# A change to a kernel

A Trainium2 kernel in raw Bass. Each change is traced through the code before it is run; then its result is given, and at the end why.

## The inputs

From the reference program:

~~~python
kernel_name = 'mk_xattn_ffn_d1_seqx_r4_ae64a7'
~~~

The reference program's inputs, by name, type and shape:

~~~text
x: float32 [4, 512, 512]
ctx_1024: float32 [4, 512, 256]
L0_xattn_in_proj_w: float32 [512, 256]
L0_xattn_conv_w: float32 [512, 1, 4]
L0_xattn_conv_b: float32 [512]
L0_xattn_x_proj_w: float32 [48, 512]
L0_xattn_dt_proj_w: float32 [512, 16]
L0_xattn_dt_proj_b: float32 [512]
L0_xattn_A_log: float32 [512, 16]
L0_xattn_D: float32 [512]
L0_ffn_factors: float32 [8, 512, 512]
L0_ffn_bias: float32 [512]
~~~

## The kernel

This version passes the check below. Parts that the changes do not touch are left out, as marked.

~~~python
from contextlib import ExitStack
import concourse.bass as bass
from concourse import mybir
ALU = mybir.AluOpType
ACT = mybir.ActivationFunctionType
F32 = mybir.dt.float32
U32 = mybir.dt.uint32
P = 128
BATCH, L, DM = 4, 512, 256
DI, N, TAPS, RANK = 512, 16, 4, 16
KB = DI // P
CB = DM // P
FR = 8
PAIRS = N // 2
STEPS = BATCH * KB
EPS = 1e-5
# ... lines 17 to 20 left out
def build(nc, x, ctxT, w_inT, channel, x_projT, dt_wT, factors, bias, out):
    bc_dram = nc.dram_tensor("bc_scratch", (BATCH, 2 * N, L), F32, kind="Internal").ap()
    with ExitStack() as ctx:
        def sb(name, shape, dt=F32):
            return ctx.enter_context(nc.sbuf_tensor(name, shape, dt))
        def ps(name, shape):
            return ctx.enter_context(nc.psum_tensor(name, shape, F32))
        def sem(name):
            return ctx.enter_context(nc.semaphore(name))
        ident = sb("ident", [P, P])
        diag_d = sb("diag_d", [P, KB, P])
        ones_row = sb("ones_row", [P, P])
        bias_row = sb("bias_row", [P, DI])
        w_in = sb("w_in", [P, CB, DI])
        chan = sb("chan", [P, KB, TAPS + 2 + N])
        cw = chan[:, :, 0:TAPS]
        cb = chan[:, :, TAPS]
        dsk = chan[:, :, TAPS + 1]
        a_log = chan[:, :, TAPS + 2:]
        w_x = sb("w_x", [P, KB, 2 * N + BC_ROW])
        w_dt = sb("w_dt", [P, DI])
        a_neg = sb("a_neg", [P, KB, N])
        fsum = sb("fsum", [P, KB, DI])
        ctx_sb = sb("ctx_sb", [P, CB, L])
        x1 = sb("x1", [P, BATCH * KB * DI])
        b_rep = sb("b_rep", [P, PAIRS, 2, L])
        c_rep = sb("c_rep", [P, PAIRS, 2, L])
        bc = sb("bc", [2 * N + BC_ROW, L])
        dt_low = sb("dt_low", [P, L])
        u = sb("u", [P, 2, KB, L])
# ... lines 51 to 60 stand in the diff
        m_dt = sb("m_dt", [P, L], mybir.dt.uint8)
        dt = sb("dt", [P, 2, L])
        dtu = sb("dtu", [P, 2, L])
        dbu = sb("dbu", [P, 2, 2, L])
        h = sb("h", [P, H_RING, 2, L])
# ... lines 66 to 74 stand in the diff
        y = ps("y", [P, L])
        work0 = ps("work0", [P, L])
        work1 = ps("work1", [P, L])
        work2 = ps("work2", [P, L])
        w_in_landed, w_x_landed, w_dt_landed, bias_landed, ch_landed = (
            sem(f"{n}_landed") for n in ("w_in", "w_x", "w_dt", "bias", "ch"))
        ctx_landed = sem("ctx_landed")
        x_landed = sem("x_landed")
# ... lines 83 to 85 left out
        da_zero = sem("da_zero")
        diag_ready = sem("diag_ready")
        a_exp = sem("a_exp")
        a_ready = sem("a_ready")
        f_landed = sem("f_landed")
        f_scaled = sem("f_scaled")
# ... lines 92 to 101 stand in the diff
        bc_stored = sem("bc_stored")
        b_landed = [sem(f"b_landed{j}") for j in range(PAIRS)]
        c_landed = [sem(f"c_landed{j}") for j in range(PAIRS)]
        d_mm, d_abs, d_exp, d_ln, d_sq, d_poly, d_mask, d_sel, d_dt, d_dtu = (
            sem(f"d_{n}") for n in ("mm", "abs", "exp", "ln", "sq", "poly", "mask", "sel", "dt", "dtu"))
        y_init = sem("y_init")
        exp_done = sem("exp_done")
        mulb = sem("mulb")
        scanned = sem("scanned")
        mulc = sem("mulc")
        summed = sem("summed")
# ... lines 113 to 123 stand in the diff
        @block.sync
        def _(sp):
            sp.dma_start(ctx_sb[:], ctxT[:, 0, :].rearrange("(c p) l -> p c l", p=P)).then_inc(ctx_landed, 16)
            sp.dma_start(w_in[:], w_inT.rearrange("(c p) e -> p c e", p=P)).then_inc(w_in_landed, 16)
            sp.dma_start(chan[:], channel.rearrange("(k p) t -> p k t", p=P)).then_inc(ch_landed, 16)
            sp.dma_start(w_x[:], x_projT.rearrange("(k p) e -> p k e", p=P)).then_inc(w_x_landed, 16)
# ... lines 130 to 137 left out
            def spread_bc(b):
# ... lines 139 to 143 left out
                for j in range(PAIRS):
                    if b > 0:
                        sp.wait_ge(mulb, b * (KB * PAIRS) - PAIRS + j + 1)
                    sp.dma_start(b_rep[:, j].rearrange("p i l -> p (i l)"),
                                 rows[:, 2 * j * L:(2 * j + 2) * L].to_broadcast([P, 2 * L])).then_inc(b_landed[j], 16)
                    if b > 0:
                        sp.wait_ge(mulc, b * (KB * PAIRS) - PAIRS + j + 1)
                    sp.dma_start(c_rep[:, j].rearrange("p i l -> p (i l)"),
# ... lines 152 to 164 stand in the diff
                    store(b - 2, KB - 1)
                if b >= 1:
                    store(b - 1, 0)
                if b + 2 < BATCH:
                    sp.wait_ge(in_mm, (b + 2) * KB)
                    sp.wait_ge(ctx_landed, (b + 2) * 16)
# ... lines 171 to 183 left out
        def _(pe):
            def in_proj(bank, k):
                for c in range(CB):
                    mm = pe.matmul(bank[:], w_in[:, c, k * P:(k + 1) * P], ctx_sb[:, c, :],
                                   start=(c == 0), stop=(c == CB - 1))
                mm.then_inc(in_mm, 1)
            def x_proj(ub, ks):
                for k in ks:
                    mm = pe.matmul(work2[0:2 * N + BC_ROW, :], w_x[:, k, :], u[:, ub % 2, k, :], start=(k == 0),
                                   stop=(k == KB - 1))
                if KB - 1 in ks:
                    mm.then_inc(x_mm, 1)
            def dt_proj(k):
                pe.matmul(work2[:], w_dt[:, k * P:(k + 1) * P], dt_low[:], start=True, stop=True).then_inc(d_mm, 1)
# ... lines 198 to 215 stand in the diff
                    mm = pe.matmul(y[:], ident[:], h[:, j % H_RING, i, :], start=False,
                                   stop=(j == PAIRS - 1 and i == 1))
# ... lines 218 to 268 stand in the diff
            for k in range(KB):
                pe.wait_ge(u_done, k + 1)
                x_proj(0, [k])
            pe.wait_ge(w_dt_landed, 16)
            pe.wait_ge(bc_evac, 1)
# ... lines 274 to 276 left out
            pe.wait_ge(diag_ready, KB)
            pe.wait_ge(conv, 3 * KB)
            for s in range(STEPS):
                if s == KB + 1:
# ... lines 281 to 340 stand in the diff
                    act.wait_ge(bc_stored, b * 16)
                    act.wait_ge(d_mm, b * KB)
                act.activation(bc[BC_ROW:BC_ROW + 2 * N, :], work2[BC_ROW:BC_ROW + 2 * N, :], ACT.Copy
                               ).then_inc(bc_evac, 1)
                act.activation(dt_low[0:RANK, :], work2[0:RANK, :], ACT.Copy).then_inc(dtl_evac, 1)
# ... lines 346 to 350 left out
            def d_exp_(n):
                act.wait_ge(d_abs, n + 1)
                act.activation(e_dt[:], e_dt[:], ACT.Exp, scale=-1.0).then_inc(d_exp, 1)
            def d_ln_(n):
                act.wait_ge(d_exp, n + 1)
# ... lines 356 to 373 stand in the diff
                    act.wait_ge(t_ffn, t)
                act.activation(xnT[:].rearrange("p k l -> p (k l)"), work1[:], ACT.Copy).then_inc(t_xnT, 1)
            def decay(s, k, j, i):
                act.activation(dA[:, j % 2, i, 1:L], dt[:, k % 2, 1:L], ACT.Exp,
                               scale=a_neg[:, k, 2 * j + i:2 * j + i + 1]).then_inc(exp_done, 1)
            def step(s):
# ... lines 380 to 538 stand in the diff
                dve.wait_ge(mulb, s * PAIRS + j + 1)
                if s * PAIRS + j >= H_RING:
                    dve.wait_ge(summed, s * PAIRS + j + 1 - H_RING)
                dve.tensor_tensor_scan(h[:, j % H_RING].rearrange("p i l -> p (i l)"),
                                       dA[:, j % 2].rearrange("p i l -> p (i l)"),
                                       dbu[:, j % 2].rearrange("p i l -> p (i l)"), 0.0, ALU.mult, ALU.add
                                       ).then_inc(scanned, 1)
            def times_c(b, s, j):
                dve.wait_ge(scanned, s * PAIRS + j + 1)
                dve.wait_ge(c_landed[j], (b + 1) * 16)
# ... lines 549 to 612 stand in the diff
            dve.memset(w_dt[:], 0.0)
            dve.memset(bias_row[:], 0.0)
# ... lines 615 to 656 stand in the diff
                pool.tensor_tensor(dtu[:, k % 2, :], dt[:, k % 2, :], u[:, n // KB % 2, k, :], ALU.mult).then_inc(d_dtu, 1)
            def times_b(b, s, k, j):
                pool.wait_ge(b_landed[j], (b + 1) * 16)
                if s * PAIRS + j >= 2:
                    pool.wait_ge(scanned, s * PAIRS + j - 1)
                pool.tensor_tensor(dbu[:, j % 2], b_rep[:, j],
                                   dtu[:, k % 2, :].unsqueeze(1).to_broadcast([P, 2, L]), ALU.mult).then_inc(mulb, 1)
            def load_factor(r):
                src = factors[r].rearrange("(k p) e -> p k e", p=P)
                if r == 0:
                    pool.dma_start(fsum[:], src).then_inc(f_landed, 16)
                else:
                    pool.wait_ge(f_landed, r * 16)
# ... lines 670 to 698 stand in the diff
    import concourse.bacc as bacc
    from concourse.bass_utils import run_bass_kernel_spmd
    a = {n: np.asarray(v) for n, v in inputs.items()}
    f32 = np.float32
    xp = np.zeros((DI, BC_ROW + 2 * N), f32)
# ... lines 704 to 724 left out
~~~

## The check

Each version is built for the chip and then run in the instruction-level simulator with its race detector on. The run must end, and the outputs must be finite and agree with the reference within bounds. A version can fail by a data race, a semaphore race, a deadlock, NaN or inf, wrong values, a read of memory that it has not written, or a refusal by the build. The simulator fills memory that was never written with NaN and refuses most reads of bytes that still belong to an earlier tile. The race detector takes semaphore waits and drains, with what follows from them, as order. Queue order serves between TensorE's matmuls and transposes, except in the row-tile case below; on another engine it does not order a compute instruction's write after an earlier compute instruction's read, whatever the distance. It also counts as data races, when nothing orders them, two engines on one PSUM bank and 32-partition quadrant, reads included; two matmuls from different row tiles of one tiling mode into one bank and quadrant; and two Pool instructions in which different Q7 cores both read or both write the same 16 partitions, the cores being counted from each operand's start partition. A wait on an engine's compute instruction covers its earlier compute instructions. Most reads of SBUF or PSUM bytes last written under another tensor's name are refused, padding included.

## Change 1, to the kernel above

~~~diff
--- before.py
+++ after.py
@@ -51,10 +51,11 @@
         acc = sb("acc", [P, 2, L])
         ut = sb("ut", [P, 2, L])
         gate = sb("gate", [P, KB, L])
+        ur = sb("ur", [P, L])
         gt = sb("gt", [P, 2, L])
-        g_stat = sb("g_stat", [P, 6])
-        g_mv = sb("g_mv", [P, 2])
-        g_r = sb("g_r", [P, 6])
+        g_stat = sb("g_stat", [P, KB, 6])
+        g_mv = sb("g_mv", [P, KB, 2])
+        g_r = sb("g_r", [P, 3, KB])
         e_dt = sb("e_dt", [P, L])
         l_dt = sb("l_dt", [P, L])
         q_dt = sb("q_dt", [P, L])
@@ -66,9 +67,9 @@
         yg = sb("yg", [P, L])
         xn = sb("xn", [P, DI])
         xnT = sb("xnT", [P, KB, P])
-        t_stat = sb("t_stat", [P, 6])
-        t_mv = sb("t_mv", [P, 2])
-        t_r = sb("t_r", [P, 6])
+        t_stat = sb("t_stat", [P, KB, 6])
+        t_mv = sb("t_mv", [P, KB, 2])
+        t_r = sb("t_r", [P, 3, KB])
         cols = sb("cols", [P, 2])
         eps_col, sq_col = cols[:, 0:1], cols[:, 1:2]
         dA = ps("dA", [P, 2, 2, L])
@@ -92,10 +93,12 @@
         in_mm = sem("in_mm")
         tap = sem("tap")
         conv = sem("conv")
-        u_abs, u_exp, u_ln, u_arg, u_sig, u_done = (sem(f"u_{n}") for n in ("abs", "exp", "ln", "arg", "sig", "done"))
-        g_bn, g_aggr, g_lnv, g_expv, g_newton, g_zn = (
-            sem(f"g_{n}") for n in ("bn", "aggr", "lnv", "expv", "newton", "zn"))
-        g_abs, g_exp, g_ln, g_arg, g_sig, g_done = (sem(f"g_{n}") for n in ("abs", "exp", "ln", "arg", "sig", "done"))
+        u_abs, u_exp, u_relu, u_ln, u_arg, u_sig, u_done = (
+            sem(f"u_{n}") for n in ("abs", "exp", "relu", "ln", "arg", "sig", "done"))
+        g_bn, g_aggr, g_lnv, g_expv, g_nb, g_zn, g_exp, g_ln, g_sig, g_done = (
+            sem(f"g_{n}") for n in ("bn", "aggr", "lnv", "expv", "nb", "zn", "exp", "ln", "sig", "done"))
+        f_bn, f_aggr, f_lnv, f_expv, f_nb, f_zn, f_exp, f_ln, f_sig, f_done = (
+            sem(f"f_{n}") for n in ("bn", "aggr", "lnv", "expv", "nb", "zn", "exp", "ln", "sig", "done"))
         x_mm = sem("x_mm")
         bc_evac = sem("bc_evac")
         dtl_evac = sem("dtl_evac")
@@ -113,11 +116,20 @@
         gated = sem("gated")
         y_turned = sem("y_turned")
         x1_added = sem("x1_added")
-        t_bn, t_aggr, t_lnv, t_expv, t_newton, t_xn, t_turned, t_xnT, t_ffn, t_final = (
-            sem(f"t_{n}") for n in ("bn", "aggr", "lnv", "expv", "newton", "xn", "turned", "xnT", "ffn", "final"))
+        t_bn, t_aggr, t_lnv, t_expv, t_nb, t_xn, t_turned, t_xnT, t_ffn, t_final = (
+            sem(f"t_{n}") for n in ("bn", "aggr", "lnv", "expv", "nb", "xn", "turned", "xnT", "ffn", "final"))
+        z_bn, z_aggr, z_lnv, z_expv, z_nb, z_xn, z_turned, z_xnT, z_ffn, z_final = (
+            sem(f"z_{n}") for n in ("bn", "aggr", "lnv", "expv", "nb", "xn", "turned", "xnT", "ffn", "final"))
         out_stored = sem("out_stored")
         def x1_block(b, k):
             return x1[:, bass.ds(b * (KB * DI) + k * DI, DI)]
+        acc_of = lambda n: h[:, n, 0, :] if n < KB else acc[:, n % 2, :]
+        ut_of = lambda n: h[:, n, 1, :] if n < KB else ut[:, n % 2, :]
+        first_banks = [work0, work1, work2, y]
+        z_turn_bank = [dA[:, i // 2, i % 2, :] for i in range(KB)]
+        z_ffn_bank = [work2, work0, work1, y]
+        first_gates = gate[:, 0:KB - 1, :].rearrange("p k l -> p (k l)")
+        first_gt = x1[:, (BATCH - 1) * KB * DI:(BATCH * KB - 1) * DI]
         def x1_columns(b, k):
             return x1[:, bass.ds(b * (KB * DI), KB * DI)].rearrange("p (t d) -> p t d", t=KB)[:, :, k * P:(k + 1) * P]
         block = ctx.enter_context(nc.Block())
@@ -152,13 +164,18 @@
                                  rows[:, (N + 2 * j) * L:(N + 2 * j + 2) * L].to_broadcast([P, 2 * L])
                                  ).then_inc(c_landed[j], 16)
             def store(b, k):
-                sp.wait_ge(t_final, b * KB + k + 1)
+                if b < BATCH - 1:
+                    sp.wait_ge(t_final, b * KB + k + 1)
+                else:
+                    sp.wait_ge(z_final, k + 1)
                 sp.dma_start(out[bass.ds(b, 1), k * P:(k + 1) * P, :].rearrange("b p d -> (b p) d"),
                              x1_block(b, k)).then_inc(out_stored, 16)
             spread_bc(0)
             for b in range(BATCH):
                 if b + 1 < BATCH:
                     sp.wait_ge(x_landed, (b + 1) * 16)
+                    if b + 2 == BATCH:
+                        sp.wait_ge(f_done, 1)
                     sp.dma_start(x1[:, (b + 1) * KB * DI:(b + 2) * KB * DI].rearrange("p (t d) -> p t d", t=KB),
                                  x[b + 1].rearrange("(t p) d -> p t d", p=P)).then_inc(x_landed, 16)
                 if b >= 2:
@@ -198,18 +215,20 @@
             def turn_y(s):
                 pe.wait_ge(gated, s + 1)
                 for t in range(KB):
-                    tr = pe.transpose(work1[:, t * P:(t + 1) * P], yg[:, t * P:(t + 1) * P], ident[:])
+                    tr = pe.transpose(work0[:, t * P:(t + 1) * P], yg[:, t * P:(t + 1) * P], ident[:])
                 tr.then_inc(y_turned, 1)
             def turn_xn(t):
                 pe.wait_ge(t_xn, t + 1)
                 for k in range(KB):
                     tr = pe.transpose(work1[:, k * P:(k + 1) * P], xn[:, k * P:(k + 1) * P], ident[:])
                 tr.then_inc(t_turned, 1)
-            def last_layer(t):
-                pe.wait_ge(t_xnT, t + 1)
-                for k in range(KB):
+            def last_layer(t, half):
+                if half == 0:
+                    pe.wait_ge(t_xnT, t + 1)
+                for k in (0, 1) if half == 0 else (2, 3):
                     pe.matmul(work1[:], xnT[:, k, :], fsum[:, k, :], start=(k == 0), stop=False)
-                pe.matmul(work1[:], ones_row[:], bias_row[:], start=False, stop=True).then_inc(t_ffn, 1)
+                if half == 1:
+                    pe.matmul(work1[:], ones_row[:], bias_row[:], start=False, stop=True).then_inc(t_ffn, 1)
             def state_sum(s, j):
                 pe.wait_ge(mulc, s * PAIRS + j + 1)
                 for i in range(2):
@@ -218,51 +237,59 @@
                 mm.then_inc(summed, 1)
             def step(s):
                 b, k = divmod(s, KB)
+                nu, nt = s + KB + 2, s - KB
+                turns = k == KB - 1 and b + 1 < BATCH
                 for j in range(PAIRS):
-                    if j == 0:
-                        if k == KB - 1 and b < BATCH - 1:
-                            pe.wait_ge(u_done, s + KB - 2)
-                            pe.wait_ge(d_dt, s + 1)
-                            x_proj(b + 1, range(KB - 1))
-                            pe.wait_ge(u_done, s + KB + 1)
-                            x_proj(b + 1, [KB - 1])
-                        if s + 5 < STEPS:
-                            pe.wait_ge(ctx_landed, ((s + 5) // KB + 1) * 16)
-                            pe.wait_ge(conv, (s + 5) * 3)
-                            in_proj(work0, (s + 5) % KB)
+                    if j == 0 and turns:
+                        pe.wait_ge(u_done, s + KB - 2)
+                        pe.wait_ge(d_dt, s + 1)
+                        x_proj(b + 1, (0, 1))
                     if j == 1:
                         pe.wait_ge(u_done, s + 1)
                         if s > 0:
                             pe.wait_ge(gated, s)
                         pe.matmul(y[:], diag_d[:, k, :], u[:, b % 2, k, :], start=True, stop=False
                                   ).then_inc(y_init, 1)
-                    if j == 2 and s >= KB + 1:
-                        last_layer(s - KB - 1)
-                    if j == 3 and s + 1 < STEPS:
-                        if k == KB - 1:
-                            pe.wait_ge(bc_evac, b + 2)
-                            pe.wait_ge(dtl_evac, b + 2)
+                        if turns:
+                            pe.wait_ge(u_done, s + KB + 1)
+                            x_proj(b + 1, (2, 3))
+                    if j == 2 and s > 0:
+                        pe.wait_ge(conv, min(s + KB + 2, STEPS) * 3)
+                        turn_y(s - 1)
+                    if j == 3:
+                        if s + 1 < STEPS:
+                            if k == KB - 1:
+                                pe.wait_ge(bc_evac, b + 2)
+                                pe.wait_ge(dtl_evac, b + 2)
+                            else:
+                                pe.wait_ge(d_dt, s + 1)
+                            dt_proj((k + 1) % KB)
+                        if nt >= 1:
+                            last_layer(nt - 1, 0)
+                    if j == 4 and nt >= 1:
+                        last_layer(nt - 1, 1)
+                    if j == 5 and nu < STEPS:
+                        pe.wait_ge(ctx_landed, (nu // KB + 1) * 16)
+                        if s > 0:
+                            pe.wait_ge(x1_added, s)
                         else:
-                            pe.wait_ge(d_dt, s + 1)
-                        dt_proj((k + 1) % KB)
-                    if j == 4 and s > 0:
-                        if s >= KB + 1:
-                            pe.wait_ge(t_final, s - KB)
-                        turn_y(s - 1)
+                            pe.wait_ge(conv, KB * 3 + 3)
+                        in_proj(work0, nu % KB)
                     if j > 0:
                         state_sum(s, j - 1)
-                if s >= KB:
-                    pe.wait_ge(x1_added, s)
-                    turn_xn(s - KB)
+                if nt >= 0:
+                    if nt >= 1:
+                        pe.wait_ge(t_final, nt)
+                    turn_xn(nt)
                 state_sum(s, PAIRS - 1)
-            banks = [work0, work1, work2, y]
             pe.wait_ge(ctx_landed, 16)
             pe.wait_ge(w_in_landed, 16)
             for k in range(KB):
-                in_proj(banks[k], k)
+                in_proj(first_banks[k], k)
             pe.wait_ge(ctx_landed, 32)
-            pe.wait_ge(conv, 3)
+            pe.wait_ge(conv, 6)
             in_proj(work0, 0)
+            in_proj(work1, 1)
             pe.wait_ge(w_x_landed, 16)
             pe.wait_ge(pads_ready, 1)
             pe.wait_ge(conv, 9)
@@ -281,60 +308,71 @@
                     pe.wait_ge(f_scaled, 1)
                     pe.wait_ge(bias_landed, 16)
                 step(s)
-            last_layer(STEPS - KB - 1)
+            last_layer(STEPS - KB - 1, 0)
+            last_layer(STEPS - KB - 1, 1)
+            turn_y(STEPS - 1)
+            pe.wait_ge(scanned, STEPS * PAIRS)
+            for i in range(KB):
+                pe.wait_ge(z_xn, i + 1)
+                for k in range(KB):
+                    tr = pe.transpose(z_turn_bank[i][:, k * P:(k + 1) * P], h[:, i, 0, k * P:(k + 1) * P], ident[:])
+                tr.then_inc(z_turned, 1)
+            pe.wait_ge(x1_added, STEPS)
             pe.wait_ge(t_final, STEPS - KB)
-            turn_y(STEPS - 1)
-            for t in range(STEPS - KB, STEPS):
-                if t == STEPS - KB:
-                    pe.wait_ge(x1_added, STEPS)
-                else:
-                    pe.wait_ge(t_final, t)
-                turn_xn(t)
-                last_layer(t)
+            for i in range(KB):
+                pe.wait_ge(z_xnT, i + 1)
+                for k in range(KB):
+                    pe.matmul(z_ffn_bank[i][:], h[:, i, 1, k * P:(k + 1) * P], fsum[:, k, :], start=(k == 0), stop=False)
+                pe.matmul(z_ffn_bank[i][:], ones_row[:], bias_row[:], start=False, stop=True).then_inc(z_ffn, 1)
         @block.scalar
         def _(act):
             def conv_tap(bank, n, k):
                 act.wait_ge(in_mm, n + 1)
-                if n >= 2:
+                if n >= KB + 2:
                     act.wait_ge(u_done, n - 1)
-                act.activation(acc[:, k % 2, :], bank[:], ACT.Identity, bias=cb[:, k:k + 1],
+                act.activation(acc_of(n), bank[:], ACT.Identity, bias=cb[:, k:k + 1],
                                scale=cw[:, k, TAPS - 1:TAPS]).then_inc(tap, 1)
-            def u_abs_(n, k):
+            def u_abs_(n):
                 act.wait_ge(conv, n * 3 + 3)
-                act.activation(ut[:, k % 2, :], acc[:, k % 2, :], ACT.Abs).then_inc(u_abs, 1)
-            def u_exp_(n, k):
+                act.activation(ut_of(n), acc_of(n), ACT.Abs).then_inc(u_abs, 1)
+            def u_exp_(n):
                 act.wait_ge(u_abs, n + 1)
-                act.activation(ut[:, k % 2, :], ut[:, k % 2, :], ACT.Exp, scale=-1.0).then_inc(u_exp, 1)
-            def u_ln_(n, k):
+                act.activation(ut_of(n), ut_of(n), ACT.Exp, scale=-1.0).then_inc(u_exp, 1)
+            def u_relu_(n):
+                if n > 0:
+                    act.wait_ge(u_arg, n)
+                act.activation(ur[:], acc_of(n), ACT.Relu, scale=-1.0).then_inc(u_relu, 1)
+            def u_ln_(n):
                 act.wait_ge(u_exp, n + 1)
-                act.activation(ut[:, k % 2, :], ut[:, k % 2, :], ACT.Ln, bias=1.0).then_inc(u_ln, 1)
-            def u_sig_(n, k):
+                act.activation(ut_of(n), ut_of(n), ACT.Ln, bias=1.0).then_inc(u_ln, 1)
+            def u_sig_(n):
                 act.wait_ge(u_arg, n + 1)
-                act.activation(ut[:, k % 2, :], ut[:, k % 2, :], ACT.Exp).then_inc(u_sig, 1)
-            def g_lnv_(n):
-                act.wait_ge(g_aggr, n + 1)
-                act.activation(g_r[:, 0:1], g_mv[:, 1:2], ACT.Ln, bias=eps_col).then_inc(g_lnv, 1)
-            def g_expv_(n):
-                act.wait_ge(g_lnv, n + 1)
-                act.activation(g_r[:, 1:2], g_r[:, 0:1], ACT.Exp, scale=-0.5).then_inc(g_expv, 1)
-            def g_zn_(b, k, n):
-                act.wait_ge(g_newton, n * 4 + 4)
-                act.activation(gate[:, k, :], x1_block(b, k), ACT.Identity, bias=g_r[:, 5:6],
-                               scale=g_r[:, 4:5]).then_inc(g_zn, 1)
-            def g_abs_(n, k):
-                act.wait_ge(g_zn, n + 1)
-                if n >= 2:
-                    act.wait_ge(g_done, n - 1)
-                act.activation(gt[:, k % 2, :], gate[:, k, :], ACT.Abs).then_inc(g_abs, 1)
-            def g_exp_(n, k):
-                act.wait_ge(g_abs, n + 1)
-                act.activation(gt[:, k % 2, :], gt[:, k % 2, :], ACT.Exp, scale=-1.0).then_inc(g_exp, 1)
-            def g_ln_(n, k):
-                act.wait_ge(g_exp, n + 1)
-                act.activation(gt[:, k % 2, :], gt[:, k % 2, :], ACT.Ln, bias=1.0).then_inc(g_ln, 1)
-            def g_sig_(n, k):
-                act.wait_ge(g_arg, n + 1)
-                act.activation(gt[:, k % 2, :], gt[:, k % 2, :], ACT.Exp).then_inc(g_sig, 1)
+                act.activation(ut_of(n), ut_of(n), ACT.Exp, scale=-1.0).then_inc(u_sig, 1)
+            def lnv(r, mv, ks, after, n, done):
+                act.wait_ge(after, n)
+                act.activation(r[:, 0, ks], mv[:, ks, 1], ACT.Ln, bias=eps_col).then_inc(done, 1)
+            def expv(r, ks, after, n, done):
+                act.wait_ge(after, n)
+                act.activation(r[:, 1, ks], r[:, 0, ks], ACT.Exp, scale=-0.5).then_inc(done, 1)
+            def norm(dst, b, k, r, done):
+                act.activation(dst, x1_block(b, k), ACT.Identity, bias=r[:, 2, k:k + 1],
+                               scale=r[:, 1, k:k + 1]).then_inc(done, 1)
+            def g_zn_(n):
+                if n >= KB:
+                    act.wait_ge(gated, n - KB + 1)
+                act.wait_ge(g_nb, n - 2)
+                norm(gate[:, n % KB, :], n // KB, n % KB, g_r, g_zn)
+            def g_exp_(n):
+                act.wait_ge(g_zn, n - 2)
+                if n >= 5:
+                    act.wait_ge(g_done, n - 4)
+                act.activation(gt[:, n % 2, :], gate[:, n % KB, :], ACT.Exp, scale=-1.0).then_inc(g_exp, 1)
+            def g_ln_(n):
+                act.wait_ge(g_exp, n - 2)
+                act.activation(gt[:, n % 2, :], gt[:, n % 2, :], ACT.Ln, bias=1.0).then_inc(g_ln, 1)
+            def g_sig_(n):
+                act.wait_ge(g_ln, n - 2)
+                act.activation(gt[:, n % 2, :], gt[:, n % 2, :], ACT.Exp, scale=-1.0).then_inc(g_sig, 1)
             def x_evac(b):
                 act.wait_ge(x_mm, b + 1)
                 if b > 0:
@@ -356,18 +394,11 @@
                 act.activation(l_dt[:], e_dt[:], ACT.Ln, bias=1.0).then_inc(d_ln, 1)
             def d_sq_(n):
                 act.activation(q_dt[:], e_dt[:], ACT.Square, scale=SQ_SCALE, bias=sq_col).then_inc(d_sq, 1)
-            def t_lnv_(t):
-                act.wait_ge(t_aggr, t + 1)
-                act.activation(t_r[:, 0:1], t_mv[:, 1:2], ACT.Ln, bias=eps_col).then_inc(t_lnv, 1)
-            def t_expv_(t):
-                act.wait_ge(t_lnv, t + 1)
-                act.activation(t_r[:, 1:2], t_r[:, 0:1], ACT.Exp, scale=-0.5).then_inc(t_expv, 1)
-            def t_xn_(b, k, t):
-                act.wait_ge(t_newton, t * 4 + 4)
+            def t_xn_(t):
+                act.wait_ge(t_nb, t + 1)
                 if t > 0:
                     act.wait_ge(t_turned, t)
-                act.activation(xn[:], x1_block(b, k), ACT.Identity, bias=t_r[:, 5:6], scale=t_r[:, 4:5]
-                               ).then_inc(t_xn, 1)
+                norm(xn[:], t // KB, t % KB, t_r, t_xn)
             def t_xnT_(t):
                 act.wait_ge(t_turned, t + 1)
                 if t > 0:
@@ -380,159 +411,153 @@
                 b, k = divmod(s, KB)
                 nu, ng, nt = s + KB + 1, s + KB - 1, s - KB
                 is_u, is_g, is_t, is_d = nu < STEPS, ng < STEPS, nt >= 0, s + 1 < STEPS
-                g_ends = 1 <= s and ng - 1 < STEPS
                 for j in range(PAIRS):
-                    if j == 2:
-                        if nt >= 1:
-                            t_xnT_(nt - 1)
-                        if is_g:
-                            g_lnv_(ng)
-                        if g_ends:
-                            g_sig_(ng - 1, (ng - 1) % KB)
-                    if j == 3 and k == KB - 1 and is_d:
-                        x_evac(b + 1)
-                    if j == 4 and is_u:
-                        u_abs_(nu, nu % KB)
+                    if j == 2 and is_u:
+                        u_exp_(nu)
+                    if j == 3:
+                        if k == KB - 1 and is_d:
+                            x_evac(b + 1)
+                        if is_u:
+                            u_relu_(nu)
+                            u_ln_(nu)
+                    if j == 4 and is_g:
+                        expv(g_r, slice(ng % KB, ng % KB + 1), g_lnv, ng - 2, g_expv)
                     if j == 5:
                         if is_u:
-                            u_ln_(nu, nu % KB)
+                            u_sig_(nu)
                         if is_d:
                             d_abs_(s + 1)
                     if j == 6 and is_d:
                         d_ln_(s + 1)
                         d_sq_(s + 1)
-                    if j == 7:
-                        if is_u:
-                            u_sig_(nu, nu % KB)
-                        if is_g:
-                            g_abs_(ng, ng % KB)
+                    if j == 7 and is_g:
+                        g_zn_(ng)
                     if s * PAIRS + j >= 2:
                         act.wait_ge(scanned, s * PAIRS + j - 1)
                     decay(s, k, j, 0)
-                    if j == 2:
-                        if is_g:
-                            g_expv_(ng)
-                        if is_u:
-                            conv_tap(work0, nu, nu % KB)
-                    if j == 4 and is_u:
-                        u_exp_(nu, nu % KB)
-                    if j == 5 and is_d:
-                        d_exp_(s + 1)
-                    if j == 6 and is_g:
-                        if s > 0:
-                            act.wait_ge(gated, s)
-                        g_zn_(ng // KB, ng % KB, ng)
-                    if j == 7 and is_t:
-                        t_lnv_(nt)
-                        t_expv_(nt)
+                    if j == 1 and is_u:
+                        u_abs_(nu)
+                    if j == 2 and nt >= 1:
+                        t_xnT_(nt - 1)
+                    if j == 3 and is_g:
+                        lnv(g_r, g_mv, slice(ng % KB, ng % KB + 1), g_aggr, ng - 2, g_lnv)
+                    if j == 5:
+                        if is_d:
+                            d_exp_(s + 1)
+                        if is_t:
+                            lnv(t_r, t_mv, slice(k, k + 1), t_aggr, nt + 1, t_lnv)
+                    if j == 6:
+                        if is_t:
+                            expv(t_r, slice(k, k + 1), t_lnv, nt + 1, t_expv)
+                        if nu + 1 < STEPS:
+                            conv_tap(work0, nu + 1, (nu + 1) % KB)
+                    if j == 7 and is_g:
+                        g_exp_(ng)
                     decay(s, k, j, 1)
+                    if s == 0 and j == 1:
+                        act.wait_ge(f_zn, 3)
+                        act.activation(first_gt, first_gates, ACT.Exp, scale=-1.0).then_inc(f_exp, 1)
+                    if s == 0 and j == 3:
+                        act.wait_ge(f_exp, 1)
+                        act.activation(first_gt, first_gt, ACT.Ln, bias=1.0).then_inc(f_ln, 1)
+                    if s == 0 and j == 5:
+                        act.wait_ge(f_ln, 1)
+                        act.activation(first_gt, first_gt, ACT.Exp, scale=-1.0).then_inc(f_sig, 1)
                     if j == 4 and s == 2:
                         act.wait_ge(f_landed, FR * 16)
                         act.activation(fsum[:], fsum[:], ACT.Copy, scale=FR ** -0.5).then_inc(f_scaled, 1)
                 if is_g:
-                    g_exp_(ng, ng % KB)
-                    g_ln_(ng, ng % KB)
+                    g_ln_(ng)
+                    g_sig_(ng)
                 if is_t:
-                    t_xn_(nt // KB, nt % KB, nt)
+                    t_xn_(nt)
             act.preload_act_table_set("natural_log_exp_and_others")
-            banks = [work0, work1, work2, y]
             act.wait_ge(ch_landed, 16)
             act.wait_ge(pads_ready, 1)
+            act.activation(a_neg[:], a_log, ACT.Exp).then_inc(a_exp, 1)
+            act.wait_ge(a_exp, 1)
+            act.activation(a_neg[:], a_neg[:], ACT.Copy, scale=-1.0).then_inc(a_ready, 1)
             for k in range(KB):
-                conv_tap(banks[k], k, k)
-                u_abs_(k, k)
-                u_exp_(k, k)
-                u_ln_(k, k)
-                u_sig_(k, k)
+                conv_tap(first_banks[k], k, k)
+                if k == 1:
+                    u_abs_(0)
+                    u_exp_(0)
+                    u_relu_(0)
+                    u_ln_(0)
+            for k in range(1, KB):
+                u_abs_(k)
+                u_exp_(k)
+                u_relu_(k)
+                u_ln_(k)
+                u_sig_(k - 1)
+            conv_tap(work0, KB, 0)
+            conv_tap(work1, KB + 1, 1)
+            u_sig_(KB - 1)
+            act.wait_ge(x_landed, 16)
+            lnv(g_r, g_mv, slice(0, 3), f_aggr, 3, f_lnv)
+            expv(g_r, slice(0, 3), f_lnv, 1, f_expv)
+            act.wait_ge(f_nb, 1)
+            for k in range(KB - 1):
+                norm(gate[:, k, :], 0, k, g_r, f_zn)
             x_evac(0)
+            u_abs_(KB)
+            u_exp_(KB)
             d_abs_(0)
             d_exp_(0)
             d_ln_(0)
             d_sq_(0)
-            act.activation(a_neg[:], a_log, ACT.Exp).then_inc(a_exp, 1)
-            act.wait_ge(a_exp, 1)
-            act.activation(a_neg[:], a_neg[:], ACT.Copy, scale=-1.0).then_inc(a_ready, 1)
-            act.wait_ge(x_landed, 16)
-            for k in range(KB - 1):
-                g_lnv_(k)
-                g_expv_(k)
-                g_zn_(0, k, k)
-                g_abs_(k, k)
-                g_exp_(k, k)
-                g_ln_(k, k)
-                g_sig_(k, k)
-            conv_tap(work0, KB, 0)
-            u_abs_(KB, 0)
-            u_exp_(KB, 0)
-            u_ln_(KB, 0)
-            u_sig_(KB, 0)
+            u_relu_(KB)
+            u_ln_(KB)
             act.wait_ge(a_ready, 1)
             act.wait_ge(da_zero, 1)
             for s in range(STEPS):
                 act.wait_ge(d_dt, s + 1)
+                if s == 0:
+                    u_sig_(KB)
                 step(s)
             t_xnT_(STEPS - KB - 1)
-            for k in range(KB):
-                t = STEPS - KB + k
-                t_lnv_(t)
-                t_expv_(t)
-                t_xn_(BATCH - 1, k, t)
-                t_xnT_(t)
+            lnv(t_r, t_mv, slice(0, KB), z_aggr, KB, z_lnv)
+            expv(t_r, slice(0, KB), z_lnv, 1, z_expv)
+            act.wait_ge(z_nb, 1)
+            act.wait_ge(summed, STEPS * PAIRS)
+            for i in range(KB):
+                norm(h[:, i, 0, :], BATCH - 1, i, t_r, z_xn)
         @block.vector
         def _(dve):
-            def conv_rest(bank, n, k):
-                for i in range(1, TAPS):
-                    if i == 1:
-                        dve.wait_ge(tap, n + 1)
-                    else:
-                        dve.wait_ge(conv, n * 3 + i - 1)
-                    dve.scalar_tensor_tensor(out=acc[:, k % 2, i:L], in0=bank[:, 0:L - i],
-                                             scalar=cw[:, k, TAPS - 1 - i:TAPS - i], in1=acc[:, k % 2, i:L],
-                                             op0=ALU.mult, op1=ALU.add).then_inc(conv, 1)
-            def u_arg_(n, k):
-                dve.wait_ge(u_ln, n + 1)
-                dve.scalar_tensor_tensor(out=ut[:, k % 2, :], in0=acc[:, k % 2, :], scalar=0.0, in1=ut[:, k % 2, :],
-                                         op0=ALU.min, op1=ALU.subtract).then_inc(u_arg, 1)
-            def g_stats(b, k, n):
-                if n > 0:
-                    dve.wait_ge(g_zn, n)
-                dve.bn_stats(g_stat[:], x1_block(b, k)).then_inc(g_bn, 1)
-                dve.wait_ge(g_bn, n + 1)
-                dve.bn_aggr(g_mv[:], g_stat[:]).then_inc(g_aggr, 1)
-            def refine(r, mv, done, n):
-                dve.scalar_tensor_tensor(out=r[:, 2:3], in0=mv[:, 1:2], scalar=EPS, in1=r[:, 1:2],
-                                         op0=ALU.add, op1=ALU.mult).then_inc(done, 1)
-                dve.wait_ge(done, n * 4 + 1)
-                dve.scalar_tensor_tensor(out=r[:, 3:4], in0=r[:, 2:3], scalar=-0.5, in1=r[:, 1:2],
+            def conv_part(bank, n, k, i):
+                if i == 1:
+                    dve.wait_ge(tap, n + 1)
+                else:
+                    dve.wait_ge(conv, n * 3 + i - 1)
+                dve.scalar_tensor_tensor(out=acc_of(n)[:, i:L], in0=bank[:, 0:L - i],
+                                         scalar=cw[:, k, TAPS - 1 - i:TAPS - i], in1=acc_of(n)[:, i:L],
+                                         op0=ALU.mult, op1=ALU.add).then_inc(conv, 1)
+            def stats(stat, b, k, done):
+                dve.bn_stats(stat[:, k, :], x1_block(b, k)).then_inc(done, 1)
+            def aggr(mv, stat, k, after, n, done):
+                dve.wait_ge(after, n)
+                dve.bn_aggr(mv[:, k, :], stat[:, k, :]).then_inc(done, 1)
+            def shift(r, mv, ks, after, n, done):
+                dve.wait_ge(after, n)
+                dve.scalar_tensor_tensor(out=r[:, 2, ks], in0=mv[:, ks, 0], scalar=-1.0, in1=r[:, 1, ks],
                                          op0=ALU.mult, op1=ALU.mult).then_inc(done, 1)
-                dve.wait_ge(done, n * 4 + 2)
-                dve.scalar_tensor_tensor(out=r[:, 4:5], in0=r[:, 3:4], scalar=1.5, in1=r[:, 1:2],
-                                         op0=ALU.add, op1=ALU.mult).then_inc(done, 1)
-                dve.wait_ge(done, n * 4 + 3)
-                dve.scalar_tensor_tensor(out=r[:, 5:6], in0=mv[:, 0:1], scalar=-1.0, in1=r[:, 4:5],
-                                         op0=ALU.mult, op1=ALU.mult).then_inc(done, 1)
-            def g_refine(n):
-                dve.wait_ge(g_expv, n + 1)
-                refine(g_r, g_mv, g_newton, n)
-            def g_arg_(n, k):
-                dve.wait_ge(g_ln, n + 1)
-                dve.scalar_tensor_tensor(out=gt[:, k % 2, :], in0=gate[:, k, :], scalar=0.0, in1=gt[:, k % 2, :],
-                                         op0=ALU.min, op1=ALU.subtract).then_inc(g_arg, 1)
-            def softplus(n, k):
+            def softplus_parts(n):
                 dve.wait_ge(d_exp, n + 1)
                 dve.tensor_scalar(m_dt[:], e_dt[:], POLY_BELOW, None, ALU.is_ge).then_inc(d_mask, 1)
                 dve.wait_ge(d_sq, n + 1)
                 dve.scalar_tensor_tensor(out=q_dt[:], in0=q_dt[:], scalar=13.0 / 16.0, in1=e_dt[:],
                                          op0=ALU.add, op1=ALU.mult).then_inc(d_poly, 1)
+            def softplus_select(n):
                 dve.wait_ge(d_ln, n + 1)
                 dve.wait_ge(d_mask, n + 1)
                 dve.wait_ge(d_poly, n + 1)
                 dve.copy_predicated(q_dt[:], m_dt[:], l_dt[:]).then_inc(d_sel, 1)
+            def softplus_sum(n):
                 dve.wait_ge(d_sel, n + 1)
                 if n >= 2:
                     dve.wait_ge(exp_done, (n - 1) * (2 * PAIRS))
                     dve.wait_ge(d_dtu, n - 1)
-                dve.scalar_tensor_tensor(out=dt[:, k % 2, :], in0=work2[:], scalar=0.0, in1=q_dt[:],
+                dve.scalar_tensor_tensor(out=dt[:, n % 2, :], in0=work2[:], scalar=0.0, in1=q_dt[:],
                                          op0=ALU.max, op1=ALU.add).then_inc(d_dt, 1)
             def scan(s, j):
                 dve.wait_ge(exp_done, (s * PAIRS + j) * 2 + 2)
@@ -549,64 +574,66 @@
                 dve.tensor_tensor(h[:, j % H_RING], h[:, j % H_RING], c_rep[:, j], ALU.mult).then_inc(mulc, 1)
             def gate_y(s):
                 dve.wait_ge(summed, (s + 1) * PAIRS)
-                dve.wait_ge(g_done, s + 1)
+                if s < KB - 1:
+                    dve.wait_ge(f_done, 1)
+                else:
+                    dve.wait_ge(g_done, s - KB + 2)
                 if s > 0:
                     dve.wait_ge(y_turned, s)
                 dve.tensor_tensor(yg[:], y[:], gate[:, s % KB, :], ALU.mult).then_inc(gated, 1)
             def add_x1(s):
                 b, k = divmod(s, KB)
                 dve.wait_ge(y_turned, s + 1)
-                dve.wait_ge(g_zn, (b + 1) * KB)
-                dve.tensor_tensor(x1_columns(b, k), work1[:].rearrange("p (t d) -> p t d", t=KB),
+                dve.wait_ge(g_zn, b * KB + 1)
+                dve.tensor_tensor(x1_columns(b, k), work0[:].rearrange("p (t d) -> p t d", t=KB),
                                   x1_columns(b, k), ALU.add).then_inc(x1_added, 1)
-            def t_stats(b, k, t):
-                dve.wait_ge(x1_added, (b + 1) * KB)
-                if t > 0:
-                    dve.wait_ge(t_xn, t)
-                dve.bn_stats(t_stat[:], x1_block(b, k)).then_inc(t_bn, 1)
-                dve.wait_ge(t_bn, t + 1)
-                dve.bn_aggr(t_mv[:], t_stat[:]).then_inc(t_aggr, 1)
-            def t_refine(t):
-                dve.wait_ge(t_expv, t + 1)
-                refine(t_r, t_mv, t_newton, t)
-            def t_final_(b, k, t):
+            def t_final_(t):
                 dve.wait_ge(t_ffn, t + 1)
-                dve.tensor_tensor(x1_block(b, k), work1[:], x1_block(b, k), ALU.add).then_inc(t_final, 1)
+                dve.tensor_tensor(x1_block(t // KB, t % KB), work1[:], x1_block(t // KB, t % KB), ALU.add
+                                  ).then_inc(t_final, 1)
             def step(s):
                 b, k = divmod(s, KB)
-                nu, ng, nt = s + KB + 1, s + KB - 1, s - KB
-                is_u, is_g, is_t, is_d = nu < STEPS, ng < STEPS, nt >= 0, s + 1 < STEPS
-                g_ends = 1 <= s and ng - 1 < STEPS
+                nv, ng, nt = s + KB + 2, s + KB - 1, s - KB
+                is_c, is_g, is_t, is_d = nv < STEPS, ng < STEPS, nt >= 0, s + 1 < STEPS
+                gb, gk = divmod(ng, KB)
                 for j in range(PAIRS):
-                    if j == 0:
-                        if is_g:
-                            dve.wait_ge(x_landed, (ng // KB + 1) * 16)
-                            g_stats(ng // KB, ng % KB, ng)
-                        if g_ends:
-                            g_arg_(ng - 1, (ng - 1) % KB)
                     if j == 1 and s > 0:
                         gate_y(s - 1)
-                    if j == 2:
-                        if is_u:
-                            conv_rest(work0, nu, nu % KB)
-                        if is_g:
-                            g_refine(ng)
-                    if j == 4 and nt >= 1:
-                        t_final_((nt - 1) // KB, (nt - 1) % KB, nt - 1)
-                    if j == 5:
-                        if s > 0:
-                            add_x1(s - 1)
-                        if is_u:
-                            u_arg_(nu, nu % KB)
+                    if j == 2 and is_g:
+                        aggr(g_mv, g_stat, gk, g_bn, ng - 2, g_aggr)
+                    if j == 3 and s > 0:
+                        add_x1(s - 1)
+                    if j == 4 and is_t:
+                        aggr(t_mv, t_stat, k, t_bn, nt + 1, t_aggr)
+                    if j == 6:
+                        if nt >= 1:
+                            t_final_(nt - 1)
+                        if is_d:
+                            softplus_parts(s + 1)
+                    if j == 7:
+                        if is_d:
+                            softplus_sum(s + 1)
                         if is_t:
-                            t_stats(nt // KB, nt % KB, nt)
+                            shift(t_r, t_mv, slice(k, k + 1), t_expv, nt + 1, t_nb)
+                        if is_c:
+                            conv_part(work0, nv, nv % KB, 1)
+                    scan(s, j)
+                    if j == 1 and is_g:
+                        dve.wait_ge(x_landed, (gb + 1) * 16)
+                        stats(g_stat, gb, gk, g_bn)
+                    if j == 3 and is_t:
+                        dve.wait_ge(x1_added, (nt // KB + 1) * KB)
+                        stats(t_stat, b - 1, k, t_bn)
+                    if j == 4 and is_g:
+                        shift(g_r, g_mv, slice(gk, gk + 1), g_expv, ng - 2, g_nb)
                     if j == 6 and is_d:
-                        softplus(s + 1, (k + 1) % KB)
-                    if j == 7 and is_t:
-                        t_refine(nt)
-                    scan(s, j)
+                        softplus_select(s + 1)
+                    if j == 7 and is_c:
+                        conv_part(work0, nv, nv % KB, 2)
                     if j > 0:
                         times_c(b, s, j - 1)
+                if is_c:
+                    conv_part(work0, nv, nv % KB, 3)
                 times_c(b, s, PAIRS - 1)
             dve.memset(eps_col, EPS)
             dve.memset(sq_col, -0.75 * SQ_SCALE)
@@ -615,42 +642,57 @@
             dve.memset(ones_row[:], 1.0)
             dve.memset(dt_low[:], 1.0).then_inc(pads_ready, 1)
             dve.memset(dA[:, :, :, 0:1], 0.0).then_inc(da_zero, 1)
-            banks = [work0, work1, work2, y]
             for k in range(KB):
-                conv_rest(banks[k], k, k)
-                u_arg_(k, k)
+                for i in range(1, TAPS):
+                    conv_part(first_banks[k], k, k, i)
             dve.wait_ge(ident_ready, 1)
             dve.wait_ge(ch_landed, 16)
             for k in range(KB):
                 dve.tensor_scalar(diag_d[:, k, :], ident[:], dsk[:, k:k + 1], None, ALU.mult).then_inc(diag_ready, 1)
-            softplus(0, 0)
+            for i in range(1, TAPS):
+                for n in (KB, KB + 1):
+                    conv_part(first_banks[n - KB], n, n - KB, i)
             dve.wait_ge(x_landed, 16)
             for k in range(KB - 1):
-                g_stats(0, k, k)
-                g_refine(k)
-                g_arg_(k, k)
-            conv_rest(work0, KB, 0)
-            u_arg_(KB, 0)
+                stats(g_stat, 0, k, f_bn)
+            for k in range(KB - 1):
+                aggr(g_mv, g_stat, k, f_bn, k + 1, f_aggr)
+            shift(g_r, g_mv, slice(0, KB - 1), f_expv, 1, f_nb)
+            softplus_parts(0)
+            softplus_select(0)
+            softplus_sum(0)
             for s in range(STEPS):
                 step(s)
-            t_final_(BATCH - 2, KB - 1, STEPS - KB - 1)
             gate_y(STEPS - 1)
+            t_final_(STEPS - KB - 1)
             add_x1(STEPS - 1)
-            for k in range(KB):
-                t = STEPS - KB + k
-                t_stats(BATCH - 1, k, t)
-                t_refine(t)
-                t_final_(BATCH - 1, k, t)
+            dve.wait_ge(x1_added, STEPS)
+            for i in range(KB):
+                stats(t_stat, BATCH - 1, i, z_bn)
+            for i in range(KB):
+                aggr(t_mv, t_stat, i, z_bn, i + 1, z_aggr)
+            shift(t_r, t_mv, slice(0, KB), z_expv, 1, z_nb)
+            for i in range(KB):
+                dve.wait_ge(z_turned, i + 1)
+                dve.tensor_copy(h[:, i, 1, :], z_turn_bank[i]).then_inc(z_xnT, 1)
+            for i in range(KB):
+                dve.wait_ge(z_ffn, i + 1)
+                dve.tensor_tensor(x1_block(BATCH - 1, i), z_ffn_bank[i][:], x1_block(BATCH - 1, i), ALU.add
+                                  ).then_inc(z_final, 1)
         @block.gpsimd
         def _(pool):
-            def u_times(n, k):
+            def u_plus(n):
+                pool.wait_ge(u_relu, n + 1)
+                pool.wait_ge(u_ln, n + 1)
+                pool.tensor_tensor(ut_of(n), ur[:], ut_of(n), ALU.add).then_inc(u_arg, 1)
+            def u_times(n):
                 pool.wait_ge(u_sig, n + 1)
                 if n >= 2 * KB:
                     pool.wait_ge(y_init, n - 2 * KB + 1)
-                pool.tensor_tensor(u[:, n // KB % 2, k, :], acc[:, k % 2, :], ut[:, k % 2, :], ALU.mult).then_inc(u_done, 1)
-            def g_times(n, k):
-                pool.wait_ge(g_sig, n + 1)
-                pool.tensor_tensor(gate[:, k, :], gate[:, k, :], gt[:, k % 2, :], ALU.mult).then_inc(g_done, 1)
+                pool.tensor_tensor(u[:, n // KB % 2, n % KB, :], acc_of(n), ut_of(n), ALU.mult).then_inc(u_done, 1)
+            def g_times(n):
+                pool.wait_ge(g_sig, n - 2)
+                pool.tensor_tensor(gate[:, n % KB, :], gate[:, n % KB, :], gt[:, n % 2, :], ALU.mult).then_inc(g_done, 1)
             def dt_times_u(n, k):
                 pool.wait_ge(d_dt, n + 1)
                 pool.wait_ge(u_done, n + 1)
@@ -670,29 +712,37 @@
                     pool.dma_start(fsum[:], src, accum_op=ALU.add).then_inc(f_landed, 16)
             def step(s):
                 b, k = divmod(s, KB)
-                nu, ng = s + KB + 1, s + KB - 1
+                nu, ng = s + KB + 1, s + KB - 2
                 for j in range(PAIRS):
-                    if j == 3 and 1 <= s and ng - 1 < STEPS:
-                        g_times(ng - 1, (ng - 1) % KB)
+                    if j == 2 and s >= 1 and ng < STEPS:
+                        g_times(ng)
+                    if j == 4 and nu < STEPS:
+                        u_plus(nu)
+                    if j == 6 and nu < STEPS:
+                        u_times(nu)
                     if s == 0:
                         load_factor(j)
                     times_b(b, s, k, j)
+                if s == 0:
+                    pool.wait_ge(f_sig, 1)
+                    pool.tensor_tensor(first_gates, first_gates, first_gt, ALU.mult).then_inc(f_done, 1)
                 if s + 1 < STEPS:
                     dt_times_u(s + 1, (k + 1) % KB)
-                if nu < STEPS:
-                    u_times(nu, nu % KB)
             pool.memset(ident[:], 0.0).then_inc(ident_zero, 1)
             pool.wait_ge(ident_zero, 1)
             pool.affine_select(out=ident[:], in_=ident[:], compare_op=ALU.not_equal, fill=1.0, base=0,
                                pattern=[[-1, P]], channel_multiplier=1).then_inc(ident_ready, 1)
-            for k in range(KB):
-                u_times(k, k)
+            u_plus(0)
+            for k in range(1, KB):
+                u_plus(k)
+                u_times(k - 1)
+            u_times(KB - 1)
             dt_times_u(0, 0)
-            for k in range(KB - 1):
-                g_times(k, k)
-            u_times(KB, 0)
+            u_plus(KB)
             for s in range(STEPS):
                 pool.wait_ge(d_dtu, s + 1)
+                if s == 0:
+                    u_times(KB)
                 step(s)
 def kernel(**inputs):
     import numpy as np
~~~

### Trace

1. Hunks in order.
 - Buffers: adds `ur` [P, L]; widens `g_stat`, `g_mv`, `g_r` and the three `t_` ones to per-k slots.
 - Semaphores: new `u_relu`, `g_nb`, and the `f_*` and `z_*` families; the Newton and arg ones go.
 - Aliases: `acc_of`/`ut_of` put units n < 4 into `h[:, n, 0/1, :]`; `first_gt` lies in batch 3 of `x1`; `z_turn_bank` in `dA`; `z_ffn_bank` in the work banks and `y`.
 - SP: `store` of batch 3 waits `z_final`; the batch 3 load waits `f_done`.
 - PE: `turn_y` moves to `work0`; `last_layer` is halved; `in_proj` runs six units ahead; the preamble projects units 4 and 5 into `work0` and `work1`; new tail.
 - ACT: new sigmoid chain, `lnv`/`expv`/`norm`, a batched first-gate chain, new tail.
 - DVE: `conv_rest` becomes `conv_part`, one tap per call; new step order, preamble and tail.
 - Pool: `u_plus`, shifted `g_times`, `f_done`.

2. Scratch aliasing in `h`. Could the first scan overwrite `h[:, 0]` while `u_times(0)` still reads it? `scan` waits `mulb`; the `times_b` that increments it stands on Pool after `u_times(0)` to `u_times(KB - 1)`, and a wait on an engine's compute instruction covers its earlier compute instructions. ACT's reads of those slots precede `u_ln` and `u_sig`, on which Pool waited. `H_RING` is in left-out lines, so whether four slots exist cannot be read; nothing printed speaks against it.

3. `first_gt` in `x1`. Written by ACT's Exp at s = 0 before any read, under the name `x1`. The load of batch 3 occurs at b = 2, where `b + 2 == BATCH` adds `sp.wait_ge(f_done, 1)`; Pool's product that raises `f_done` is the last reader. Ordered.

4. Sigmoid chain. `ut` becomes ln(1 + exp(-|x|)), `ur` is relu(-x), their sum is ln(1 + exp(-x)), and Exp with scale -1 gives the sigmoid. `ur` has one slot; `u_relu_(n)` waits `u_arg` at n, so unit n-1 was consumed. For n = 6, `conv_tap` waits `u_done` at 5, which frees `acc[:, 0]` and `ut[:, 0]` from unit 4. The arithmetic and slots hold.

5. Gate counts. Units 0 to 2 use `f_*`; unit n ≥ 3 has count n-2 on `g_*`. For n = 3, `g_zn_` waits `g_nb` at 1, and `shift` in step 0 gives that. `gate_y(3)` waits `g_done` at 1, from `g_times(3)` in Pool's step 1; `gate_y(15)` waits 13, the count of unit 15. `add_x1(4)` waits `g_zn` at 5, unit 7, the last block of batch 1. Consistent.

6. The `conv` semaphore. `conv_part` reads:
 `if i == 1: dve.wait_ge(tap, n + 1)`, else `dve.wait_ge(conv, n * 3 + i - 1)`, then `.then_inc(conv, 1)`.
 The threshold assumes that every tap of units 0 to n-1 was counted before unit n's tap i. First preamble loop, k outer and i inner: unit 0 tap 2 waits 1, tap 3 waits 2, ending at 3; unit 3 tap 2 waits 10 with 10 counted, tap 3 waits 11, ending at 12. That loop agrees.

7. Second preamble loop: `for i in range(1, TAPS):` outside, `for n in (KB, KB + 1):` inside. Does the interleaving satisfy the thresholds? By hand, starting from 12:
 - i = 1, n = 4: waits `tap` at 5; count becomes 13.
 - i = 1, n = 5: waits `tap` at 6; count becomes 14.
 - i = 2, n = 4: waits `conv` at 4·3+1 = 13; count becomes 15.
 - i = 2, n = 5: waits `conv` at 5·3+1 = 16; the count can be at most 15.
 The instruction that would raise it to 16 is the one behind this wait, on the same DVE queue.

8. Could another engine increment `conv`? The only `.then_inc(conv, 1)` shown is in `conv_part`, which runs on DVE; the old `conv_rest` is gone. PE and ACT only wait on it: `pe.wait_ge(conv, 6)`, `pe.wait_ge(conv, 3 * KB)`, `act.wait_ge(conv, n * 3 + 3)`. The left-out lines inside the block belong to SP, to PE just before its wait on `diag_ready`, and to ACT's `d_abs_`; nothing suggests that they count convolution taps. Engines run their own streams and meet only through semaphores, as the Trainium skill's architecture page states, so a DVE stopped at its wait issues nothing later.

9. Is the point reached? Taps 5 and 6 come from ACT's `conv_tap(work0, KB, 0)` and `conv_tap(work1, KB + 1, 1)`. They need `in_mm` 5 and 6; PE issues those after `conv` ≥ 6, which units 0 and 1 supply. Before them ACT runs `u_abs_` to `u_ln_` of units 0 to 3, needing `conv` up to 12 and Pool's `u_arg`. Pool goes `u_plus(0)`, `u_plus(1)`, `u_times(0)` and so on; ACT issues `u_relu_(k)`, `u_ln_(k)`, then `u_sig_(k - 1)`, so each side finds its partner. `diag_d` needs only `ident_ready` and `ch_landed`. DVE therefore reaches the fourth call.

10. What follows: `f_bn` and `f_aggr` never rise, ACT stops at `lnv(g_r, ..., f_aggr, 3, f_lnv)`, `d_dt` never rises, and SP's stores wait on `t_final` for ever.

11. Could a race in the part that runs come first? `work0` and `work1` are refilled only after `conv` 6, which follows both ACT's tap and DVE's three reads of each bank. `x_proj` into `work2` waits `conv` 9. Distinct banks keep ACT and DVE apart on other units. Of `acc[:, 0]` and `acc[:, 1]`, units 4 and 5 are the first users. No unordered pair appears.

12. Space: `ur` adds 2 KiB per partition and the statistics a few hundred bytes, so growth is small. The new operands are SBUF or PSUM on ACT and DVE, and Pool touches SBUF only.

13. Weighing: the DVE self-wait at `conv` ≥ 16 with 15 counted is met on every schedule, before the main loop starts. The forecast is a hang in the preamble.

Verdict before the run: it deadlocks (chance of passing: 2 in 100).

### Result

The version deadlocked.

~~~text
DeadlockException: Deadlock detected!
simulate(): machine quiescent with 29 timeline(s) still parked — deadlock:
  core 0 I-1142: parked on SemWait { wait: SyncWait { sync_type: semaphore, id: 137, ant_name: Some("f_aggr"), wait_mode: sem_ge_imm, wait_value: Some(3), wait_reg: None }, receive_overhead_ns: 8 }
  core 0 I-2205: parked on SemWait { wait: SyncWait { sync_type: semaphore, id: 118, ant_name: Some("conv"), wait_mode: sem_ge_imm, wait_value: Some(16), wait_reg: None }, receive_overhead_ns: 7 }
[cut]
~~~

## Trying a fix

Step 7 found this fault: I-2205, parked on `conv` at 16, is unit 5's tap 2 behind a count of 15. I-1142, parked on `f_aggr` at 3, is step 10's consequence. Putting units outside taps restores the numbering that every `conv` wait assumes; the message is cut afterwards.

~~~diff
--- before.py
+++ after.py
@@ -650,6 +650,6 @@
             for k in range(KB):
                 dve.tensor_scalar(diag_d[:, k, :], ident[:], dsk[:, k:k + 1], None, ALU.mult).then_inc(diag_ready, 1)
-            for i in range(1, TAPS):
-                for n in (KB, KB + 1):
+            for n in (KB, KB + 1):
+                for i in range(1, TAPS):
                     conv_part(first_banks[n - KB], n, n - KB, i)
             dve.wait_ge(x_landed, 16)
~~~

Unit 4 now waits 13 and 14 and ends at 15; unit 5 waits 16 and 17 and ends at 18. PE's wait for 15 before refilling `work0` then truly covers unit 4, and `u_abs_(5)` finds 18. The main loop already finishes each unit in turn. No storage or count is added. The risk is a fault behind the hang, in the long new schedule, the left-out lines or the accuracy without the Newton step. Chance of passing: 86 in 100.

The patched version passed the check.

The pass confirms the diagnosis: with units outermost the preamble no longer stops, and nothing that the hang hid failed the check, though the patched version was not run on a chip. The patch cures the fault and gives up only the alternation of units 4 and 5 in the preamble. With new thresholds in `conv_part` alone, PE's `conv` wait at `KB * 3 + 3` could be met before unit 4's tap 3; the refill of `work0` would then rest on PE's earlier waits on `mulc` in that step, which cover the DVE's preamble.

## Why change 1 failed

The deciding rule, a semaphore value that can no longer be reached, comes from the code and the message. Before the change, `conv_rest` finished all taps of one unit, which kept the thresholds in order. A chip would be harmed as well (not run there): the Trainium skill's page on debugging hangs lists an unsatisfiable set of semaphore waits as a cause of kernel hangs.

The trace in hindsight. The forecast was right, and step 7 decided it.
Step 10 is false in "SP's stores wait on `t_final` for ever". SP never reaches a store: at b = 0 `sp.wait_ge(in_mm, (b + 2) * KB)` needs 8, while PE's preamble issues 4 + 2 = 6 projections and cannot go past `bc_evac`, which comes after ACT's stop. SP parks there at the latest.
Step 1 is false in "the Newton and arg ones go": `g_arg` goes, but `u_arg` stays, now raised by Pool's `u_plus`, as step 4 uses it.
Step 8 rested partly on left-out lines for other increments of `conv`; the result settles that doubt. Step 2 left `H_RING` open; the patched version's pass, with `h[:, 3]` in use, bears out that four slots exist.

To carry over. When a loop nest over semaphore-counted work is reordered, run the wait thresholds by hand in the new issue order, since a formula such as `n * 3 + i - 1` holds only for one order of increments on that queue.
